# A change to a kernel

A Trainium2 kernel in raw Bass. Each change is traced through the code before it is run; then its result is given, and at the end why.

## The inputs

The reference program's inputs, by name, type and shape:

~~~text
x: float32 [384, 1024]
src: int32 [12288]
dst: int32 [12288]
edge_type_5: int32 [12288]
L0_gnn_edge_type_weights: float32 [4]
L0_gnn_wq: float32 [1024, 1024]
L0_gnn_bq: float32 [1024]
L0_gnn_wk: float32 [1024, 1024]
L0_gnn_bk: float32 [1024]
L0_gnn_wv: float32 [1024, 1024]
L0_gnn_bv: float32 [1024]
L0_gnn_wiq: float32 [1024, 1024]
L0_gnn_biq: float32 [1024]
L0_gnn_wik: float32 [1024, 1024]
L0_gnn_bik: float32 [1024]
L0_gnn_wiv: float32 [1024, 1024]
L0_gnn_biv: float32 [1024]
L0_gnn_wo: float32 [1024, 1024]
L0_gnn_bo: float32 [1024]
L0_mix_wq: float32 [1024, 1024]
L0_mix_wk: float32 [1024, 1024]
L0_mix_wv: float32 [1024, 1024]
L0_mix_wo: float32 [1024, 1024]
L0_mix_bo: float32 [1024]
L0_ffn_expert_sel: float32 [32, 1024]
L0_ffn_keys: float32 [32, 1024, 512]
L0_ffn_values: float32 [32, 512, 1024]
~~~

## The kernel

This version passes the check below. Parts that the changes do not touch are left out, as marked.

~~~python
from contextlib import ExitStack
import concourse.bass as bass
from concourse import mybir
F32 = mybir.dt.float32
FR = mybir.dt.float32r
F16 = mybir.dt.float16
I32 = mybir.dt.int32
U32 = mybir.dt.uint32
ACT = mybir.ActivationFunctionType
ALU = mybir.AluOpType
AX_X = mybir.AxisListType.X
P = 128
N = 384
NT = N // P
D = 1024
DC = D // P
H = 16
HD = D // H
E = 12288
EC = E // P
LAYERS = EC // 2
GROUPS = [0, 3, 1, 4, 2, 5]
GROUP = 16
FAR_EDGE = 1048576.0
NE = 32
ES = 512
EF = ES // P
TOPK = 4
HALF = 512
LANES = 64
SHARE = 32
WHOLE = NE // 2
FIXED = 8
LATE = NE - 4
SHARES_MAX = 44
TURNS_MAX = 1 + (SHARES_MAX + 3) // 4
SEATS = LATE + 4 * TURNS_MAX + 4
SLOTS = WHOLE + TURNS_MAX + 2
FAR = 4096.0
NOBODY = 2048.0
NEG = -1.0e30
EPS_LN = 1e-5
EPS_MIX = 1e-6
RAW = 4
SUB = 4
RING = 8
PTS = 4
PAIRS = H // 2
EARLY = 4
SPLIT_STEP = 8
STEPS = PAIRS * NT
XRING = 18
BLOCK = 4
LEAD = 3
BIAS_PIECES = 4
TABLE_AT = 6
MAGIC = 0x5F3759DF - 0x40000000 - 0x400000
PROJ = [("mq", "F"), ("mk", "T"), ("mv", "T"), ("v", "F"), ("mo", "T"), ("q", "F"), ("v2", "T"),
        ("k", "F"), ("q2", "F"), ("k2", "F"), ("o", "T")]
CHUNKS = 4 * len(PROJ)
SUBS = 2 * CHUNKS
COLS = ["bq", "bk", "bv", "biq", "bik"]
CONSTS_AT = [("ident", P), ("after", P), ("ones", P), ("pair", P), ("iota", N), ("layer", EC), ("own", 2 * NT), ("first", NE)]
N_CONST = 4
N_ROWS = 3
def plan_jobs():
# ... lines 67 to 71 left out
    for n in names:
# ... lines 73 to 78 left out
        jobs[n] = dict(set=0 if base == "mix" else at % 2, first=bank, signals=signalled, banks=banks, sub=sub, sub_end=sub + subs, kind=kind.get(base), base=base,
                       half=int(n[-1]) if n[-1].isdigit() else 0)
        bank += banks
        signalled += banks - 1 if subs else banks
# ... lines 83 to 91 left out
def gps_layer_kernel(nc, x, edges, etw, W, cols, rows, selT, keys, values, C, xt_dram, out):
# ... lines 93 to 95 left out
    with ctx:
        def sb(name, shape, dt):
            return ctx.enter_context(nc.sbuf_tensor(name, shape, dt))
        def sem(name):
            return ctx.enter_context(nc.semaphore(name))
        arena0 = (nc.sbuf_base + 31) // 32 * 32
        arena = sb("arena", [P, 3 * 6144 + 3 * 3072 + 32 + NT * N + D + 16 * D], F32)
        def at(name, shape, dt, off):
            return nc.alloc_sbuf_tensor_at(name, shape, dt, offset=arena0 + off)
        KB = 1024
        A0, A1, A2, F0, F1, F2 = 0, 24 * KB, 48 * KB, 72 * KB, 84 * KB, 96 * KB
        MASK = 108 * KB + 128
        BIV = MASK + NT * N * 4
        RAW_AT = BIV + 4 * KB
        WH_AT, WL_AT = RAW_AT + 32 * KB, RAW_AT + 48 * KB
# ... lines 111 to 142 left out
        at_place, before = list(range(XRING)), {}
# ... lines 144 to 199 left out
        plane = [nc.dram_tensor(f"plane{k}", (N * N, 1), F32).ap() for k in range(2)]
        key_dram = nc.dram_tensor("key_dram", (E, 1), F32).ap()
        plane_rows = [p.rearrange("(t p m) o -> p t (m o)", p=P, m=N) for p in plane]
        ident, after, ones = cst["ident"], cst["after"], cst["ones"]
# ... lines 204 to 221 left out
        banks = ctx.enter_context(nc.psum_tensor("ps", [P, 8, 512], F32))
# ... lines 223 to 310 left out
        def nth_split(s):
            return s + 1
        def unit_masked(u):
            return jobs["k21"]["first"] + u + 1 if u < EARLY else att_free + u + 1
        def normed_by_act(u):
            return u % (2 * NT) == 2 * NT - 1
        elu_banks = []
        def head_rows(side):
            return slice(HD * side, HD * side + HD)
        def exps(act, u):
            act.wait_ge(s_free, unit_masked(u))
            if u >= RING:
                act.wait_ge(s_t, u - RING + 1)
            nc.scalar.activation(pr[:, u % RING, :], sm[:, u % RING, :], ACT.Exp, scale=-1.0, bias=mx[:, 1, u:u + 1],
                                 accum_out=mx[:, 2, u:u + 1]).then_inc(s_e, 1)
        def attention_act(act, split_out):
            def normed(u):
                act.wait_ge(s_rv_a, u // 2 + 1)
                nc.scalar.activation(pr[:, u % RING, :], pr[:, u % RING, :], ACT.Copy, scale=mx[:, 3, u:u + 1]).then_inc(s_pa, 1)
            def turned_even(i):
                hp, n = i // NT, i % NT
                act.wait_ge(s_t, 2 * i + 1)
                if hp >= 2:
                    act.wait_ge(s_pv, hp - 1)
                nc.scalar.activation(pT[:, 2 * (hp % 2), :, n * P:(n + 1) * P],
                                     ps[4 + 2 * i % 3][:, 0:N].rearrange("p (c n) -> p c n", n=P), ACT.Copy).then_inc(s_pt, 1)
            def pair_hi(hp):
                act.wait_ge(s_pv, hp + 1)
                nc.scalar.activation(mbh[:, hp, :], ps[7][:, 0:N], ACT.Copy).then_inc(s_oh_hi, 1)
# ... lines 340 to 351 left out
        def edge_values(link):
            typ = ef[:, 2, :]
            link(nc.vector.tensor_scalar(code[:, :], typ, 0.0, w4[:, 4, 0:1], ALU.is_equal, ALU.mult))
            for k in range(1, 4):
                link(nc.vector.tensor_scalar(junk[:, 0:EC], typ, float(k), w4[:, 4, k:k + 1], ALU.is_equal, ALU.mult))
                link(nc.vector.tensor_tensor(code[:, :], code[:, :], junk[:, 0:EC], ALU.add))
        def masked(dve, u):
            dve.wait_ge(s_s, u + 1)
            if u >= RING:
                dve.wait_ge(s_e, u - RING + 1)
            nc.vector.tensor_tensor_reduce(out=sm[:, u % RING, :], in0=ps[u % 4][:, 0:N], in1=mask[:, u // 2 % NT, :], scale=-float(HD) ** -0.5,
                                           scalar=3.0e38, op0=ALU.add, op1=ALU.min, accum_out=mx[:, 1, u:u + 1])\
                .then_inc(s_free, 1)
        def inverse(dve, i):
            dve.wait_ge(s_e, 2 * i + 2)
            nc.vector.reciprocal(mx[:, 3, 2 * i:2 * i + 2], mx[:, 2, 2 * i:2 * i + 2]).then_inc(s_rv_a, 1)
        def attention_dve(dve, split_out):
            def turned_odd(i):
                hp, n = i // NT, i % NT
                dve.wait_ge(s_t, 2 * i + 2)
                if hp >= 2:
                    dve.wait_ge(s_pv, hp - 1)
                nc.vector.tensor_copy(pT[:, 2 * (hp % 2) + 1, :, n * P:(n + 1) * P],
                                      ps[4 + (2 * i + 1) % 3][:, 0:N].rearrange("p (c n) -> p c n", n=P)).then_inc(s_pto, 1)
            def pair_lo(hp):
                dve.wait_ge(s_oh_hi, hp + 1)
                nc.vector.tensor_tensor(mbl[:, hp, :], ps[7][:, 0:N], mbh[:, hp, :].bitcast(F32), ALU.subtract).then_inc(s_o, 1)
# ... lines 379 to 391 left out
        def attention_pool(pool):
            for i in range(STEPS):
                pool.wait_ge(s_rv_a, i + 1)
                for u in (2 * i, 2 * i + 1):
                    if normed_by_act(u):
                        continue
                    nc.gpsimd.tensor_scalar(pr[:, u % RING, :], pr[:, u % RING, :], mx[:, 3, u:u + 1], None, ALU.mult).then_inc(s_p, 1)
# ... lines 399 to 412 left out
            def turn(u):
                if normed_by_act(u):
                    pe.wait_ge(s_pa, u // (2 * NT) + 1)
                else:
                    pe.wait_ge(s_p, u + 1 - u // (2 * NT))
                if u >= 3:
                    pe.wait_ge((s_pto, s_pt)[u % 2], (u - 1) // 2)
                for c in range(NT):
                    last = nc.tensor.transpose(ps[4 + u % 3][:, c * P:(c + 1) * P], pr[:, u % RING, c * P:(c + 1) * P], ident[:, :])
                last.then_inc(s_t, 1)
            def values_of(hp):
                pe.wait_ge(s_pt, NT * hp + NT)
                pe.wait_ge(s_pto, NT * hp + NT)
                if hp >= 1:
                    pe.wait_ge(s_o, hp)
                for c in range(NT):
                    for side in range(2):
                        h = 2 * hp + side
                        last = nc.tensor.matmul(ps[7][head_rows(side), 0:N], v2[:, c, h * HD:(h + 1) * HD], pT[:, h % PTS, c, :],
                                                start=(c == 0), stop=(c == NT - 1))
                last.then_inc(s_pv, 1)
# ... lines 434 to 453 left out
        def bank_filled(eng, j, b):
            if b == j["banks"] - 1 and j["sub_end"] > j["sub"]:
                eng.wait_ge(s_used, j["sub_end"])
            else:
                eng.wait_ge(s_bank, j["signals"] + b + 1)
        def split_early(name):
            k = order.index(name)
            return k + 1 == len(order) or jobs[order[k + 1]]["kind"] is not None
        def load_done(c):
            return 16 * (c // RAW + 1)
        def ring_landed(c, j):
            return 16 * (loads_before[c] + 1) + 16 * j
        def spent(c):
            return before[c] // 2 + 1
        def keys_at(s):
            return 8 * s - 4 if s >= 2 else 8 * s
        def values_at(s):
            return 8 * s + 8 if s == 1 or 2 <= s < WHOLE - 1 else 4 if s == 0 else 8 * WHOLE - 4
# ... lines 472 to 488 left out
            def expert_chunks(src_ap, first_seat, c):
                e = [sp.value_load(slotx[0:1, q:q + 1], min_val=0, max_val=NE - 1) for q in (first_seat, first_seat + 1)]
                for half in range(2):
                    for side in range(2):
                        n = c + 2 * half + side
                        sp.wait_ge(s_spent, spent(n))
                        sp.dma_start(ring[at_place[n]], src_ap[bass.ds(e[side], 1), half].rearrange("a p k n -> p (a k) n"))\
                            .then_inc(s_ring[at_place[n]], 16)
            def rows_out(sp):
                for t in range(NT):
                    sp.wait_ge(s_xt, (1, 2, 4)[t])
                    sp.dma_start(xt_dram[t * P:(t + 1) * P, :], xt[:, t, :]).then_inc(s_xtd, 16)
# ... lines 501 to 561 left out
            def rows_of_keys(k):
                g = GROUP * GROUPS[k]
                pool.dma_start(key_rows[k % 3][:, :], key_dram[g * P:(g + GROUP) * P, :].rearrange("e o -> o e").to_broadcast([P, GROUP * P]))\
                    .then_inc(s_rowk[k % 3], 16)
# ... lines 566 to 611 left out
            def pool_wait(s, value):
                pool.wait_ge(s, value)
                pool.sem_inc(s_seen, 1)
            def gather(s, p, count):
                nc.gpsimd.tensor_copy(gcol[p][:, :], gidx[:, bass.ds(s, 1)]).then_inc(s_pch, 1)
                pool_wait(s_pch, count)
                nc.gpsimd.indirect_dma_start(xg, None, xt_dram, bass.IndirectOffsetOnAxis(gcol[p][:, :].bitcast(U32), 0),
                                             bounds_check=N - 1, oob_is_err=False).then_inc(s_g[p], 16)
# ... lines 620 to 642 left out
        def _(act):
# ... lines 644 to 654 left out
            def link(ins):
                chain[0] += 1
                ins.then_inc(s_ach, 1)
                act.wait_ge(s_ach, chain[0])
            def split(upto):
                for s in range(done[0], min(upto, SUBS)):
                    c = s // 2
                    act.wait_ge(s_load[c % RAW], load_done(c))
                    if s >= SUB:
                        act.wait_ge(s_used, s - SUB + 1)
                    nc.scalar.activation(wh[:, s % SUB], raw[:, c % RAW, 2 * (s % 2):2 * (s % 2) + 2, :], ACT.Copy)\
                        .then_inc(s_hi, 1)
                done[0] = max(done[0], min(upto, SUBS))
            def bank_of(j, b):
                return ps[4 * j["set"] + b]
# ... lines 670 to 676 left out
            for name in order:
# ... lines 678 to 690 left out
                if name == "o1":
                    for to, what in ((after_h, after), (ones_h, ones), (iota_h, cst["iota"][:, 0:P])):
                        nc.scalar.activation(to, what, ACT.Copy).then_inc(s_half, 1)
                    nc.scalar.activation(rank_of_lane.rearrange("p (h a b) -> p h a b", h=P // SHARE, b=BLOCK),
                                         cst["iota"][:, 0:P].rearrange("p (h b a) -> p h a b", h=P // SHARE, b=BLOCK), ACT.Copy).then_inc(s_half, 1)
                oh_ = int(name[-1]) if name[-1].isdigit() else 0
                for b in range(j["banks"]):
                    pb = bank_of(j, b)
# ... lines 699 to 725 left out
            def turned_rows(t, half):
                act.wait_ge(s_xtt, 2 * t + half + 1)
                nc.scalar.activation(xtT[:, 4 * half:4 * half + 4, t * P:(t + 1) * P],
                                     ps[turn_banks[t][half]][:, :].rearrange("p (c t) -> p c t", t=P), ACT.Copy).then_inc(s_xtc, 1)
            def parts_out(t):
                act.wait_ge(s_part, t + 1)
                nc.scalar.activation(parts[t][:, :], ps[part_banks[t]][:, 0:P], ACT.Copy).then_inc(s_parted, 1)
            def gate_exp(t):
                act.wait_ge(s_r, t + 1)
                nc.scalar.activation(gates[:, t, :], ps[logit_banks[t]][:, NE * (t % 2):NE * (t % 2) + NE], ACT.Exp, scale=-1.0).then_inc(s_ra, 1)
# ... lines 736 to 755 left out
            for t in range(NT):
                act.wait_ge(s_1h, t + 1)
                ks = slice(t * TOPK, (t + 1) * TOPK)
                nc.scalar.activation(lane1h[:, ks, :], lane1h_h[:, ks, :], ACT.Copy).then_inc(s_lane, 1)
            def x_evict(s, p):
                act.wait_ge(s_xT, s)
                nc.scalar.activation(xgT[p][:, 0:4, :], x_halves[0], ACT.Copy).then_inc(s_xa, 1)
            def h_evict(s, gate=None, shared=False):
                if shared:
                    act.wait_ge(s_spent, 4 * s + 2)
                else:
                    act.wait_ge(s_spent, (2, 6)[s] if isinstance(s, int) and s < 2 else 4 * s)
                nc.scalar.activation(hsb[:, :], ps[0][:, :], ACT.Relu, scale=tabf[:, bass.ds(s, 1)] if gate is None else gate).then_inc(s_h, 1)
            def hT_evict(s, p):
                act.wait_ge(s_hT, s + 1)
                nc.scalar.activation(hT[p][:, :, :], ps[1][:, :].rearrange("p (c t) -> p c t", t=P), ACT.Copy).then_inc(s_he, 1)
            def y_hi(s, v, first=False, after_last=0):
                act.wait_ge(s_spent, 3 + v if first else 4 * s + 5 + v - after_last)
                if not first:
                    act.wait_ge(s_put, 6 * s - 3 + 3 * v)
                nc.scalar.activation(yh[:, v, :], ps[4 + v], ACT.Copy).then_inc(s_yh, 1)
            def act_slot(s, p, first=False, x_ahead=True):
                h_evict(s + 1)
                if x_ahead:
                    x_evict(s + 2, p)
                hT_evict(s + 1, 1 - p)
                for v in range(2):
                    y_hi(s, v, first)
# ... lines 784 to 791 left out
            y_hi(0, 0, first=True)
            x_evict(1, 1)
            y_hi(0, 1, first=True)
            act.wait_ge(s_gate, 2)
            h_evict(1)
            x_evict(2, 0)
            hT_evict(1, 1)
            act_slot(1, 1)
# ... lines 800 to 807 left out
            with act.Fori(0, turns) as i:
                h_evict(i + WHOLE, shared=True)
                hT_evict(i + WHOLE, 0)
                x_evict(i + WHOLE + 1, 0)
                for v in range(2):
                    y_hi(i + WHOLE, v, after_last=2)
        @block.vector
        def _(dve):
            chain = [0]
            def link(ins):
                chain[0] += 1
                ins.then_inc(s_dch, 1)
                dve.wait_ge(s_dch, chain[0])
            done = [0]
            units = [0]
            def same_keys(u):
                k, c = u // 4, u % 4
                if c == 0:
                    dve.wait_ge(s_rowk[k % 3], 16 * (k // 3 + 1))
                for q in range(4 * c, 4 * c + 4):
                    g = GROUP * GROUPS[k] + q
                    link(nc.vector.scalar_tensor_tensor(junk[:, :], key_rows[k % 3][:, q * P:(q + 1) * P], ef[:, 3, g:g + 1],
                                                        after[:, :], ALU.is_equal, ALU.mult, accum_out=dup[:, g:g + 1]))
                if c == 3:
                    gs = slice(GROUP * GROUPS[k], GROUP * GROUPS[k] + GROUP)
                    nc.vector.scalar_tensor_tensor(idx[:, gs], dup[:, gs], FAR_EDGE, ef[:, 3, gs], ALU.mult, ALU.add).then_inc(s_idx, 1)
            def split(upto):
                for s in range(done[0], min(upto, SUBS)):
                    dve.wait_ge(s_hi, nth_split(s))
                    nc.vector.tensor_tensor(wl[:, s % SUB], raw[:, (s // 2) % RAW, 2 * (s % 2):2 * (s % 2) + 2, :],
                                            wh[:, s % SUB].bitcast(F32), ALU.subtract).then_inc(s_lo, 1)
                    if s >= jobs["mq1"]["sub_end"]:
                        for u in range(units[0], min(units[0] + (2 if s == jobs["mk0"]["sub_end"] else 1), 4 * len(GROUPS))):
                            same_keys(u)
                            units[0] += 1
                done[0] = max(done[0], min(upto, SUBS))
            def row_stats(t, k):
                link(nc.vector.bn_stats(stats[:, t, k, :], acc[:, t, k * 512:(k + 1) * 512]))
# ... lines 846 to 875 left out
            for name in order:
                j = jobs[name]
                if name == "att":
                    attention_dve(dve, lambda: split(jobs["o0"]["sub_end"]))
                    continue
                half = int(name[-1]) if name[-1].isdigit() else 0
                base = j["base"]
                if name == "mq0":
# ... lines 884 to 966 left out
                        link(nc.vector.reciprocal(inv, den))
                        last = nc.vector.tensor_tensor(mixed[:, half, 3 * b * P:(3 * b + n) * P].rearrange("p (c k e) -> p c k e", k=2, e=HD),
                                                       view[:, :, 0:P].rearrange("p c (k e) -> p c k e", k=2),
                                                       inv.rearrange("p (c k) -> p c k", k=2)[:, :, :, None].to_broadcast([P, n, 2, HD]), ALU.mult)
                        last.then_inc(s_free, 1)
                        dve.wait_ge(s_free, j["first"] + b + 1)
                if name == "k1":
                    dve.wait_ge(s_plane, 32)
                    for t in range(NT):
                        link(nc.vector.tensor_single_scalar(is_late[:, :], late[:, t, :], 0.0, ALU.is_ge))
                        link(nc.vector.copy_predicated(mask[:, t, :], is_late[:, :].bitcast(U32), late[:, t, :]))
                if name == "o0":
                    for t in range(NT):
                        dve.wait_ge(s_free, j["first"] + t + 1 + att_units)
                        row_stats(t, 0)
                    link(nc.vector.tensor_scalar(lane_less.rearrange("p (g a b) -> p g a b", g=LANES // SHARE, b=BLOCK),
                                                 cst["iota"][:, 0:LANES].rearrange("p (g b a) -> p g a b", g=LANES // SHARE, b=BLOCK),
                                                 -float(LANES), None, ALU.add))
                    nc.vector.tensor_reduce(stack[:, :], ident.rearrange("p (q e) -> p e q", e=NE), AX_X, ALU.add).then_inc(s_stack, 1)
                    nc.vector.tensor_scalar(token, cst["own"][:, NT:2 * NT], NOBODY - FAR, None, ALU.add).then_inc(s_token, 1)
                if name == "o1":
                    dve.wait_ge(s_free, j["first"] + j["banks"] + att_units)
            rv = [0]
            def step(ins):
                rv[0] += 1
                ins.then_inc(s_rv, 1)
            def steps_done():
                dve.wait_ge(s_rv, rv[0])
            def rlink(ins):
                step(ins)
                steps_done()
            iota = cst["iota"]
            def four(a, inner):
                return a.to_broadcast([P, NT, TOPK, inner])
            def sigmoid(t0, t1):
                dve.wait_ge(s_ra, t1 + 1)
                rlink(nc.vector.tensor_scalar(gates[:, t0:t1, :], gates[:, t0:t1, :], 1.0, None, ALU.add))
                rlink(nc.vector.reciprocal(gates[:, t0:t1, :], gates[:, t0:t1, :]))
                for t in range(t0, t1):
                    step(nc.vector.max(m8[:, t, :], gates[:, t, :]))
                steps_done()
            def choose(t0, t1):
                for t in range(t0, t1):
                    step(nc.vector.max_index(i8[:, t, :], m8[:, t, :], gates[:, t, :]))
                steps_done()
                rlink(nc.vector.tensor_copy(i8f[:, t0:t1, :], i8[:, t0:t1, :]))
                rlink(nc.vector.tensor_tensor(oh[:, t0:t1, :, :], iota[:, None, None, 0:NE].to_broadcast([P, t1 - t0, TOPK, NE]),
                                              i8f[:, t0:t1, 0:TOPK, None].to_broadcast([P, t1 - t0, TOPK, NE]), ALU.is_equal))
                nc.vector.tensor_reduce(member[:, t0:t1, :], oh[:, t0:t1, :, :].rearrange("p t k e -> p t e k"), AX_X, ALU.max).then_inc(s_mem, t1 - t0)
            def lanes_of_pair0(t0, t1, made):
                dve.wait_ge(s_rank01, made)
                rlink(nc.vector.scalar_tensor_tensor(rank01[:, t0:t1, :], member[:, t0:t1, 0:2], -float(LANES),
                                                     ps[1][:, 2 * t0:2 * t1].rearrange("p (t h) -> p t h", h=2), ALU.mult, ALU.add))
                nc.vector.tensor_tensor(pair0[:, t0:t1, :].rearrange("p t (h r) -> p t h r", r=LANES),
                                        lane_less[:, None, None, :].to_broadcast([P, t1 - t0, 2, LANES]),
                                        rank01[:, t0:t1, :, None].to_broadcast([P, t1 - t0, 2, LANES]), ALU.is_equal).then_inc(s_pair0, 1)
            sigmoid(0, 2)
            choose(0, 2)
            lanes_of_pair0(0, 2, 1)
            sigmoid(2, 3)
            choose(2, 3)
            lanes_of_pair0(2, 3, 2)
            dve.wait_ge(s_r, NT + 1)
            dve.wait_ge(s_zero, 1)
            dve.wait_ge(s_movable, 1)
            ranks = ps[7][:, 0:NT * NE].rearrange("p (t e) -> p t e", e=NE)
            tot = ps[6][:, 0:NE]
            movable, zero, seat, over32 = [small[:, k, :] for k in (0, 2, 4, 6)]
            big, bigs, back, left, more, mores, early32, offset, middle = [small[:, k, :] for k in (1, 3, 5, 7, 8, 9, 10, 11, 12)]
            def tiles(row):
                return row[:, None, :].to_broadcast([P, NT, NE])
            rlink(nc.vector.scalar_tensor_tensor(big, tot, LANES + 0.5, movable, ALU.is_gt, ALU.mult))
            rlink(nc.vector.tensor_tensor_scan(bigs, big, zero, 0.0, ALU.add, ALU.add))
            step(nc.vector.tensor_scalar(back, bigs, bigs[:, NE - 1:NE], float(NE - 1), ALU.subtract, ALU.add))
            step(nc.vector.tensor_tensor(seat, iota[:, 0:NE], bigs, ALU.subtract))
            steps_done()
            rlink(nc.vector.copy_predicated(seat, big.bitcast(U32), back))
            rlink(nc.vector.tensor_scalar(over32, seat, LATE - 0.5, float(SHARE), ALU.is_ge, ALU.mult))
            dve.wait_ge(s_r, NT + 2)
            step(nc.vector.scalar_tensor_tensor(rank[:, :, :], tiles(seat), float(LANES), ranks, ALU.mult, ALU.add))
            step(nc.vector.tensor_tensor(left, tot, over32, ALU.subtract))
            step(nc.vector.tensor_tensor(beyond[:, :, :], ranks, tiles(over32), ALU.subtract))
            step(nc.vector.tensor_scalar(middle, seat, -float(SHARE), float(LANES * NE - LANES - SHARE * LATE), ALU.mult, ALU.add))
            steps_done()
            leftover = left.bitcast(I32)
            step(nc.vector.tensor_scalar(more.bitcast(I32), left, -float(LANES - SHARE + 1), 0.0, ALU.add, ALU.max))
            step(nc.vector.scalar_tensor_tensor(middle, over32, SHARE / 2.0, middle, ALU.is_gt, ALU.mult))
            steps_done()
            step(nc.vector.tensor_single_scalar(leftover, more.bitcast(I32), 5, ALU.logical_shift_right))
            step(nc.vector.scalar_tensor_tensor(further[:, :, :], ranks, LANES - 0.5, tiles(middle), ALU.is_gt, ALU.mult))
            steps_done()
            step(nc.vector.tensor_copy(more, leftover))
            step(nc.vector.tensor_tensor(rank[:, :, :], rank[:, :, :], further[:, :, :], ALU.add))
            steps_done()
            step(nc.vector.tensor_tensor_scan(mores, more, zero, 0.0, ALU.add, ALU.add))
            step(nc.vector.scalar_tensor_tensor(early32, seat, -float(LANES), over32, ALU.mult, ALU.subtract))
            steps_done()
            step(nc.vector.tensor_tensor(offset, mores, more, ALU.subtract))
            step(nc.vector.tensor_tensor(early32, early32, middle, ALU.subtract))
            steps_done()
            rlink(nc.vector.scalar_tensor_tensor(offset, offset, float(SHARE), early32, ALU.mult, ALU.add))
            rlink(nc.vector.tensor_scalar(offset, offset, float(LANES * NE + 4 * SHARE - LANES), None, ALU.add))
            rlink(nc.vector.scalar_tensor_tensor(beyond[:, :, :], beyond[:, :, :], LANES - 0.5, tiles(offset), ALU.is_gt, ALU.mult))
            rlink(nc.vector.tensor_tensor(rank[:, :, :], rank[:, :, :], beyond[:, :, :], ALU.add))
            rlink(nc.vector.tensor_tensor(picked[:, :, :, :], oh[:, :, :, :], four(rank[:, :, None, :], NE), ALU.mult))
            rlink(nc.vector.tensor_reduce(pos[:, 0, :], picked[:, :, :, :].rearrange("p t k e -> p (t k) e"), AX_X, ALU.add))
            posi = pos[:, 3, :].bitcast(I32)
            rlink(nc.vector.tensor_copy(posi, pos[:, 0, :]))
            step(nc.vector.tensor_single_scalar(pos[:, 1, :].bitcast(I32), posi, P - 1, ALU.bitwise_and))
            step(nc.vector.tensor_single_scalar(pos[:, 2, :].bitcast(I32), posi, 7, ALU.logical_shift_right))
            steps_done()
            step(nc.vector.tensor_copy(pos_h[:, 0, :], pos[:, 1, :].bitcast(I32)))
            step(nc.vector.tensor_copy(pos_h[:, 1, :], pos[:, 2, :].bitcast(I32)))
            steps_done()
            dve.wait_ge(s_half, 4)
            slot_h = pos_h[:, 1, :].rearrange("p (t k) -> p t k", k=TOPK)
            nc.vector.tensor_tensor(inslot_h[:, :, :, :], four(iota_h[:, None, None, 0:SLOTS], SLOTS), four(slot_h[:, :, :, None], SLOTS),
                                    ALU.is_equal).then_inc(s_in, 1)
            for t in range(NT):
                ks = slice(t * TOPK, (t + 1) * TOPK)
                nc.vector.tensor_tensor(lane1h_h[:, ks, :], rank_of_lane[:, None, :].to_broadcast([P, TOPK, P]),
                                        pos_h[:, 0, ks, None].to_broadcast([P, TOPK, P]), ALU.is_equal).then_inc(s_1h, 1)
            dve.wait_ge(s_r, NT + 3)
            nc.vector.tensor_scalar(gidx[:, :], ps[5][:, 0:SLOTS], -1.0, NOBODY, ALU.mult, ALU.add).then_inc(s_tab, 1)
            step(nc.vector.tensor_scalar(tokf[:, :], ps[5][:, 0:SLOTS], -1.0, NOBODY, ALU.mult, ALU.add))
            nc.vector.tensor_tensor(slot1h[:, :, :, :], inslot_h[:, :, :, :], four(m8[:, :, 0:TOPK, None], SLOTS), ALU.mult).then_inc(s_gate, 1)
            rlink(nc.vector.tensor_scalar(slots[:, :], mores[:, NE - 1:NE], 7.0, None, ALU.add))
            dve.wait_ge(s_first, 3)
            seats = iota[:, 0:NE, None].to_broadcast([P, NE, NE])
            step(nc.vector.tensor_tensor(cmp_seat[:, :, :], seat[:, None, :].to_broadcast([P, NE, NE]), seats, ALU.is_equal))
            step(nc.vector.tensor_tensor(cmp[:, :, :], mores[:, None, :].to_broadcast([P, SEATS - NE, NE]),
                                         iota[:, 0:SEATS - NE, None].to_broadcast([P, SEATS - NE, NE]), ALU.is_le))
            steps_done()
            step(nc.vector.tensor_tensor(cmp_seat[:, :, :], cmp_seat[:, :, :], iota[:, None, 0:NE].to_broadcast([P, NE, NE]), ALU.mult))
            step(nc.vector.tensor_reduce(expert_of[:, NE:SEATS], cmp[:, :, :], AX_X, ALU.add))
            steps_done()
            rlink(nc.vector.tensor_reduce(expert_of[:, 0:NE], cmp_seat[:, :, :], AX_X, ALU.add))
            rlink(nc.vector.tensor_scalar(slotx[:, :], expert_of[:, :], float(NE - 1), None, ALU.min))
            nc.vector.tensor_single_scalar(slots[:, :], slots[:, :], 2, ALU.logical_shift_right).then_inc(s_slots, 1)
            dve.wait_ge(s_slots, 1)
            def x_evict(s, p):
                dve.wait_ge(s_xT, s)
                nc.vector.tensor_copy(xgT[p][:, 4:8, :], x_halves[1]).then_inc(s_xd, 1)
            def place_of(s, p):
                nc.vector.tensor_scalar(place[p][:, :], iota[:, :], tokf[:, bass.ds(s, 1)], None, ALU.is_equal).then_inc(s_place, 1)
            def y_lo(s, v):
                dve.wait_ge(s_yh, 2 * s + v + 1)
                nc.vector.tensor_tensor(yl[:, v, :], ps[4 + v], yh[:, v, :].bitcast(F32), ALU.subtract).then_inc(s_yl, 1)
            def y_add(s, g, bank):
                dve.wait_ge(s_put, 6 * s + g + 1)
                rows_of = acc[:, g % NT, g // NT * HALF:(g // NT + 1) * HALF]
                nc.vector.tensor_tensor(rows_of, ps[bank], rows_of, ALU.add).then_inc(s_add, 1)
            def dve_slot(s, p, x_ahead=True):
                for g in range(6):
                    y_add(s - 1, g, put_banks[g])
                if x_ahead:
                    x_evict(s + 2, p)
                place_of(s, p)
                for v in range(2):
                    y_lo(s, v)
            dve.wait_ge(s_r, NT + 4)
            nc.vector.tensor_copy(tabf[:, :], ps[6][:, 0:SLOTS]).then_inc(s_gate, 1)
            place_of(0, 0)
            y_lo(0, 0)
            x_evict(1, 1)
            y_lo(0, 1)
            x_evict(2, 0)
            dve_slot(1, 1)
            with dve.Fori(1, WHOLE // 2 - 1) as j:
                for p in range(2):
                    dve_slot(2 * j + p, p)
            dve_slot(WHOLE - 2, 0)
            dve_slot(WHOLE - 1, 0, x_ahead=False)
            turns = dve.value_load(slots[0:1, 0:1], min_val=1, max_val=TURNS_MAX)
            with dve.Fori(0, turns) as i:
                for g in range(6):
                    y_add(i + WHOLE - 1, g, put_banks[g])
                x_evict(i + WHOLE + 1, 0)
                place_of(i + WHOLE, 0)
                for v in range(2):
                    y_lo(i + WHOLE, v)
            for g in range(6):
                y_add(turns + WHOLE - 1, g, end_banks[g])
        @block.tensor
        def _(pe):
            def mm3(o, ah, al, bh_, bl_, start, stop):
                nc.tensor.matmul(o, ah, bh_, start=start, stop=False)
                nc.tensor.matmul(o, ah, bl_, start=False, stop=False)
                return nc.tensor.matmul(o, al, bh_, start=False, stop=stop)
            def keep_turning(count):
                for _ in range(count):
                    nc.tensor.transpose(ps[7][:, 0:P], ident, ident)
            def keep_warm(count):
                for _ in range(count):
                    nc.tensor.matmul(ps[0][:, :], ones_h, after_h[:, None, :].to_broadcast([P, 4, P]), start=True, stop=True)
            src_of = {"mq": (xnh, xnl), "mk": (xnh, xnl), "mv": (xnh, xnl), "v": (xnh, xnl), "q": (xnh, xnl), "k": (xnh, xnl),
                      "mo": (mbh, mbl), "v2": (mah, mal), "q2": (mbh, mbl), "k2": (mah, mal), "o": (mbh, mbl)}
            needs = {"mo": "mT", "v2": "v", "q2": "q", "k2": "k", "mq": "xT"}
            end = {n: jobs[n]["first"] + jobs[n]["banks"] for n in order}
            pe.wait_ge(s_ident, 16)
            def out_part(i0, i1):
                j = jobs["o0"]
                for i in range(i0, i1):
                    s = j["sub"] + i // 2
                    if i == 0:
                        pe.wait_ge(s_free, j["free"] + att_units)
                    pe.wait_ge(s_o, i + 1)
                    pe.wait_ge(s_lo, nth_split(s))
                    for b in range(NT):
                        bs = slice(b * P, (b + 1) * P)
                        last = mm3(ps[4 * j["set"] + b][:, :], mbh[:, i, bs], mbl[:, i, bs], wh[:, s % SUB, i % 2, :], wl[:, s % SUB, i % 2, :],
                                   i == 0, i == DC - 1)
                        if i == DC - 1 and b < NT - 1:
                            last.then_inc(s_bank, 1)
                    if i % 2 == 1:
                        last.then_inc(s_used, 1)
            def mix_tile(t):
                j = jobs[f"mix{t}"]
                if t == 0:
                    pe.wait_ge(s_free, end["lin"])
                else:
                    pe.wait_ge(s_free, end[f"mix{t - 1}"])
                for c in range(DC):
                    to = ps[4 * j["set"] + c // 3]
                    last = nc.tensor.matmul(to[:, (c % 3) * (P + 2):(c % 3 + 1) * (P + 2)], mq[:, c, t * P:(t + 1) * P],
                                            kvks[:, c, :], start=True, stop=True)
                    if c % 3 == 2 or c == DC - 1:
                        last.then_inc(s_bank, 1)
            for name in order:
                j = jobs[name]
                if name == "xT1":
                    continue
                if name == "xT0":
                    keep_turning(24)
                    pe.wait_ge(s_key, 1)
                    nc.tensor.transpose(ps[0][0:EC, 0:P], ef[:, 3, :], ident).then_inc(s_keyt, 1)
                    keep_turning(16)
                    pe.wait_ge(s_keyc, 1)
                    for t in range(NT):
                        pe.wait_ge(s_xn, t + 1)
                        for o in range(DC):
                            last = nc.tensor.transpose(ps[o][:, t * P:(t + 1) * P], xn[:, t, o * P:(o + 1) * P], ident)
                            if t == NT - 1:
                                last.then_inc(s_bank, 1)
                    continue
                if name == "att":
                    attention_pe(pe, out_part)
                    continue
                if name in ("mix1", "mix2"):
                    continue
                if name == "o0":
                    continue
                half = int(name[-1]) if name[-1].isdigit() else 0
                base = j["base"]
                shift = att_units if name in ("o0", "o1") else 0
                bankwise = j["kind"] is not None and not name.startswith("o")
                if j["free"] and not bankwise:
                    pe.wait_ge(s_free, j["free"] + shift)
                bk = [ps[4 * j["set"] + b] for b in range(4)]
                if base == "mT":
                    pe.wait_ge(s_free, end["mix2"])
                    for t in range(NT):
                        for b in range(4):
                            o = 4 * half + b
                            last = nc.tensor.transpose(bk[b][:, t * P:(t + 1) * P], mixed[:, t, o * P:(o + 1) * P], ident[:, :])
                            if t == NT - 1:
                                last.then_inc(s_bank, 1)
                elif name == "lin":
                    pe.wait_ge(s_const, 16 * N_CONST)
                    pe.wait_ge(s_free, end["mv0"])
                    for c in range(DC):
                        if c == DC // 2:
                            pe.wait_ge(s_free, end["mv1"])
                        for t in range(NT):
                            last = nc.tensor.matmul(bk[c // 3][:, (c % 3) * (P + 1):(c % 3 + 1) * (P + 1)], mk[:, t, c * P:(c + 1) * P],
                                                    mv[:, t, c, :], start=(t == 0), stop=(t == NT - 1))
                        if c % 3 == 2 or c == DC - 1:
                            last.then_inc(s_bank, 1)
                elif base == "mix":
                    mix_tile(0)
                elif name == "o1":
                    for b in range(NT):
                        bs = slice(b * P, (b + 1) * P)
                        for q in range(4):
                            s = j["sub"] + q
                            if b == 0:
                                pe.wait_ge(s_lo, nth_split(s))
                            for kb in range(2):
                                i = 2 * q + kb
                                last = mm3(bk[b][:, :], mbh[:, i, bs], mbl[:, i, bs], wh[:, s % SUB, kb, :], wl[:, s % SUB, kb, :],
                                           i == 0, i == DC - 1)
                                if i == DC - 1 and b < NT - 1:
                                    last.then_inc(s_bank, 1)
                            if b == NT - 1:
                                last.then_inc(s_used, 1)
                else:
                    xh, xl = src_of[base]
                    for q in range(4):
                        s = j["sub"] + q
                        if name == "v1" and q in (1, 2):
                            mix_tile(q)
                        if base in needs and half == 0:
                            made_by = jobs[needs[base] + str(q // 2)]
                            pe.wait_ge(s_free, made_by["first"] + 2 * (q % 2) + 2)
                        if name == "k21" and q == 3:
                            for i in range(EARLY // 2):
                                scores(pe, i)
                        pe.wait_ge(s_lo, nth_split(s))
                        for kb in range(2):
                            i = 2 * q + kb
                            first, fin = q == 0 and kb == 0, q == 3 and kb == 1
                            for b in range(j["banks"]):
                                if first and bankwise and j["free"]:
                                    pe.wait_ge(s_free, j["bank_free"][b])
                                if j["kind"] == "F":
                                    bs = slice(b * P, (b + 1) * P)
                                    last = mm3(bk[b][:, 0:N], wh[:, s % SUB, kb, bs], wl[:, s % SUB, kb, bs],
                                               xh[:, i, :], xl[:, i, :], first, fin)
                                else:
                                    bs = slice(b * P, (b + 1) * P)
                                    last = mm3(bk[b][:, :], xh[:, i, bs], xl[:, i, bs],
                                               wh[:, s % SUB, kb, :], wl[:, s % SUB, kb, :], first, fin)
# ... lines 1289 to 1291 left out
            def turn_rows(t, half):
                for b in range(4):
                    last = nc.tensor.transpose(ps[turn_banks[t][half]][:, b * P:(b + 1) * P], xt[:, t, (4 * half + b) * P:(4 * half + b + 1) * P],
                                               ident[:, :])
                last.then_inc(s_xtt, 1)
            def logit_parts(t):
                for c in range(0, DC, 4):
                    pe.wait_ge(s_xtc, 2 * t + c // 4 + 1)
                    for q in range(4):
                        last = nc.tensor.matmul(ps[part_banks[t]][NE * q:NE * q + NE, 0:P], sel[:, c + q, :], xtT[:, c + q, t * P:(t + 1) * P],
                                                start=(c == 0), stop=(c == DC - 4))
                last.then_inc(s_part, 1)
            def logits(t):
                pe.wait_ge(s_parted, t + 1)
                pe.wait_ge(s_stack, 1)
                col0 = NE * (t % 2)
                nc.tensor.matmul(ps[logit_banks[t]][:, col0:col0 + NE], parts[t][:, :], stack[:, :], start=True, stop=True).then_inc(s_r, 1)
            pe.wait_ge(s_free, o1_done)
            for t in range(2):
                pe.wait_ge(s_xt, t + 1)
                for half in range(2):
                    turn_rows(t, half)
            pe.wait_ge(s_free, o1_done + 1)
            logit_parts(0)
            logits(0)
            logit_parts(1)
            pe.wait_ge(s_ra, 2)
            logits(1)
            pe.wait_ge(s_half, 3)
            keep_warm(2)
            pe.wait_ge(s_xt, NT)
            turn_rows(2, 0)
            pe.wait_ge(s_xt, NT + 1)
            turn_rows(2, 1)
            logit_parts(2)
            pe.wait_ge(s_mem, 2)
            nc.tensor.matmul(ps[1][:, 0:2], after_h, member[:, 0, 0:2], start=True, stop=True)
            nc.tensor.matmul(ps[1][:, 2:4], ones_h, member[:, 0, 0:2], start=True, stop=False)
            nc.tensor.matmul(ps[1][:, 2:4], after_h, member[:, 1, 0:2], start=False, stop=True).then_inc(s_rank01, 1)
            logits(2)
            keep_warm(2)
            zero_h = small[:, 2, :].bitcast(F16)
            pe.wait_ge(s_zero, 1)
            for half in range(2):
                nc.tensor.matmul(x_halves[half][:, :, :], ones_h, zero_h[:, None, :].to_broadcast([P, 8, HD]), start=True, stop=False)
            def tokens_of_pair0(t):
                for c in range(DC):
                    last = nc.tensor.matmul(x_halves[c // 4][:, c % 4, :], xt[:, t, c * P:(c + 1) * P], pair0[:, t, :],
                                            start=False, stop=(t == NT - 1 and c % 4 == 3))
                    if t == NT - 1 and c % 4 == 3:
                        last.then_inc(s_first, 1)
            pe.wait_ge(s_pair0, 1)
            tokens_of_pair0(0)
            pe.wait_ge(s_mem, NT)
            for t, counted in ((0, ones_h), (1, ones_h), (2, after_h)):
                last = nc.tensor.matmul(ps[1][:, 4:6], counted, member[:, t, 0:2], start=(t == 0), stop=(t == NT - 1))
            last.then_inc(s_rank01, 1)
            for t in range(NT):
                last = nc.tensor.matmul(ps[6][:, 0:NE], ones_h, member[:, t, :], start=(t == 0), stop=(t == NT - 1))
            last.then_inc(s_r, 1)
            nc.tensor.matmul(ps[7][:, 0:NT * NE], after_h, member[:, :, :].rearrange("p t e -> p (t e)"), start=True, stop=False)
            for t in range(1, NT):
                last = nc.tensor.matmul(ps[7][:, t * NE:NT * NE], ones_h, member[:, t - 1, None, :].to_broadcast([P, NT - t, NE]),
                                        start=False, stop=(t == NT - 1))
            last.then_inc(s_r, 1)
            tokens_of_pair0(1)
            pe.wait_ge(s_pair0, 2)
            tokens_of_pair0(2)
            for t in range(NT):
                last = nc.tensor.matmul(ps[1][:, 8:10], pair0[:, t, :], gates[:, t, 0:2], start=(t == 0), stop=(t == NT - 1))
            last.then_inc(s_first, 1)
            def token_table():
                for q in range(NT * TOPK):
                    if q % TOPK == 0:
                        pe.wait_ge(s_1s, q // TOPK + 1)
                        pe.wait_ge(s_1h, q // TOPK + 1)
                    last = nc.tensor.matmul(ps[5][:, 0:SLOTS], lane1h_h[:, q, :], slot1h_h[:, q // TOPK, q % TOPK, :],
                                            start=(q == 0), stop=(q == NT * TOPK - 1))
                last.then_inc(s_r, 1)
            def gate_table():
                pe.wait_ge(s_lane, NT)
                pe.wait_ge(s_gate, 1)
                for q in range(NT * TOPK):
                    last = nc.tensor.matmul(ps[6][:, 0:SLOTS], lane1h[:, q, :], slot1h[:, q // TOPK, q % TOPK, :],
                                            start=(q == 0), stop=(q == NT * TOPK - 1))
                last.then_inc(s_r, 1)
            def two_experts(c, to, what, k, kc, first, fin):
                for side in range(2):
                    half = slice(LANES * side, LANES * side + LANES)
                    if kc == 0:
                        pe.wait_ge(s_ring[at_place[c + side]], ring_landed(c + side, 0))
                    last = nc.tensor.matmul(to[half, :], what[:, k, half], ring[at_place[c + side]][:, kc, :], start=first, stop=fin)
                if kc == 3:
                    last.then_inc(s_spent, 1)
            def shared(places, to, what, half, i, first, fin):
                for k in range(4):
                    for q in range(4):
                        n = places[q] + 2 * half
                        lanes = slice(SHARE * q, SHARE * q + SHARE)
                        if k == 0:
                            pe.wait_ge(s_ring[at_place[n]], ring_landed(n, i))
                        last = nc.tensor.matmul(to[lanes, :], what[:, k, lanes], ring[at_place[n]][:, k, :],
                                                start=(first and k == 0), stop=(fin and k == 3))
                last.then_inc(s_spent, 1)
            def shared_slot(i):
                s = i + WHOLE
                pe.wait_ge(s_xa, s + 2)
                pe.wait_ge(s_h, s)
                shared(share_keys, ps[0], xgT[0][:, 0:4], 0, i, True, False)
                pe.wait_ge(s_xd, s)
                shared(share_keys, ps[0], xgT[0][:, 4:8], 1, i, False, True)
                put_block(s - 1, 0)
                h_T(s)
                x_T(s + 1, 1, 16 * i + 16 * (WHOLE // 2) + 16)
                pe.wait_ge(s_he, s + 1)
                for v in range(2):
                    pe.wait_ge(s_add, 6 * s - 3 + v)
                    shared(share_values, ps[4 + v], hT[0], v, i, True, True)
            def put(s, g, p, bank):
                v, t = g // NT, g % NT
                if g == 0:
                    pe.wait_ge(s_place, s + 1)
                if t == 0:
                    pe.wait_ge(s_yl, 2 * s + v + 1)
                to = place[p][:, t * P:(t + 1) * P]
                nc.tensor.matmul(ps[bank], to, yh[:, v, :], start=True, stop=False)
                nc.tensor.matmul(ps[bank], to, yl[:, v, :], start=False, stop=True).then_inc(s_put, 1)
            def put_block(s, p, where=put_banks):
                for g in range(6):
                    if g in (0, 1) and (not isinstance(s, int) or s >= 1):
                        pe.wait_ge(s_add, 6 * s - 1 + g)
                    if g >= 4:
                        pe.wait_ge(s_add, 6 * s - 3 + g)
                    put(s, g, p, where[g])
            def do_keys(s, p):
                if isinstance(s, int) and s == 0:
                    pe.wait_ge(s_xa, 1)
                else:
                    pe.wait_ge(s_xa, s + 2)
                    pe.wait_ge(s_h, s)
                for k in range(DC):
                    if k == DC // 2:
                        if isinstance(s, int) and s == 0:
                            pe.wait_ge(s_xa, 2)
                        else:
                            pe.wait_ge(s_xd, s)
                    if k == TABLE_AT and isinstance(s, int) and s == 0:
                        token_table()
                    two_experts(keys_at(s) + 2 * (k // 4), ps[0], xgT[p], k, k % 4, k == 0, k == DC - 1)
            def do_values(s, p, v):
                if v == 0:
                    pe.wait_ge(s_he, s + 1)
                if not isinstance(s, int) or s >= 1:
                    pe.wait_ge(s_add, 6 * s - 3 + v)
                for k in range(EF):
                    two_experts(values_at(s) + 2 * v, ps[4 + v], hT[p], k, k, k == 0, k == EF - 1)
            def x_T(s, p, landed):
                pe.wait_ge(s_g[p], landed)
                pe.wait_ge(s_xa, s + 1)
                if not isinstance(s, int) or s >= 2:
                    pe.wait_ge(s_xd, s - 1)
                for b in range(DC):
                    last = nc.tensor.transpose(ps[2 + b // 4][:, (b % 4) * P:(b % 4 + 1) * P], xg[:, b * P:(b + 1) * P], ident[:, :])
                last.then_inc(s_xT, 1)
            def h_T(s):
                pe.wait_ge(s_h, s + 1)
                if not isinstance(s, int) or s >= 1:
                    pe.wait_ge(s_he, s)
                for b in range(EF):
                    last = nc.tensor.transpose(ps[1][:, b * P:(b + 1) * P], hsb[:, b * P:(b + 1) * P], ident[:, :])
                last.then_inc(s_hT, 1)
            def pe_slot(s, p):
                do_keys(s + 1, 1 - p)
                put_block(s - 1, 1 - p)
                x_T(s + 2, p, 16 * ((s + 3) // 2))
                h_T(s + 1)
                for v in range(2):
                    do_values(s, p, v)
            do_keys(0, 0)
            gate_table()
            h_T(0)
            do_values(0, 0, 0)
            x_T(1, 1, 16)
            do_values(0, 0, 1)
            do_keys(1, 1)
            x_T(2, 0, 16)
            h_T(1)
            for s in range(1, WHOLE - 1):
                pe_slot(s, s % 2)
            put_block(WHOLE - 2, 0)
            for v in range(2):
                do_values(WHOLE - 1, 1, v)
            pe.wait_ge(s_slots, 1)
            turns = pe.value_load(slots[0:1, 0:1], min_val=1, max_val=TURNS_MAX)
            with pe.Fori(0, turns) as i:
                shared_slot(i)
            put_block(turns + WHOLE - 1, 0, end_banks)
def kernel(**inputs):
    import numpy as _np
    import concourse.bacc as _bacc
    from concourse import mybir as _mybir
    from concourse.bass_utils import run_bass_kernel_spmd as _run
    nc = _bacc.Bacc("TRN2", target_bir_lowering=False, num_devices=1)
    arrays = {}
    def given(name, a):
        a = _np.ascontiguousarray(a)
        arrays["in_" + name] = a
        return nc.dram_tensor("in_" + name, a.shape, _mybir.dt.from_np(a.dtype), kind="ExternalInput").ap()
    a = {k: _np.asarray(v) for k, v in inputs.items()}
    def edge_layout(v):
        return v.reshape(EC, P).T
    def weight_layout(w):
        return w.T.reshape(2, 4, P, 2, HALF).transpose(3, 0, 2, 1, 4).reshape(4, P, 4, HALF)
    gnn, mix, ffn = "L0_gnn_", "L0_mix_", "L0_ffn_"
    names = {"mq": mix + "wq", "mk": mix + "wk", "mv": mix + "wv", "mo": mix + "wo", "q": gnn + "wq", "k": gnn + "wk",
             "v": gnn + "wv", "q2": gnn + "wiq", "k2": gnn + "wik", "v2": gnn + "wiv", "o": gnn + "wo"}
    W = {n: given("w_" + n, weight_layout(a[names[n]])) for n, _ in PROJ}
    cols = given("cols", _np.stack([a[gnn + n].reshape(DC, P).T for n in COLS], axis=1))
    rows = {n: given("row_" + n, a[k].reshape(1, D)) for n, k in (("bo", gnn + "bo"), ("mbo", mix + "bo"), ("biv", gnn + "biv"))}
    selT = given("sel", a[ffn + "expert_sel"].reshape(NE, DC, P).transpose(2, 1, 0))
    keys = given("keys", a[ffn + "keys"].reshape(NE, 2, 4, P, ES).transpose(0, 1, 3, 2, 4))
    values = given("values", a[ffn + "values"].reshape(NE, EF, P, 2, HALF).transpose(0, 3, 2, 1, 4))
    f4 = _np.float32
    p = _np.arange(P)
    tok = _np.arange(NT)[None, :] * P + p[:, None]
    consts = {
        "ident": _np.eye(P), "after": p[None, :] > p[:, None], "ones": _np.ones((P, P)),
        "pair": (p[None, :] // HD) == (p[:, None] // HD), "iota": _np.tile(_np.arange(N), (P, 1)),
        "layer": _np.tile(4 * (_np.arange(EC) % LAYERS) + 32, (P, 1)), "own": _np.concatenate([tok, FAR - tok], axis=1),
        "first": _np.tile(P * _np.arange(NE), (P, 1)),
    }
    C = {"all": given("c_all", _np.concatenate([_np.asarray(consts[n]).astype(f4) for n, _ in CONSTS_AT], axis=1))}
    C["iotah"] = given("c_iotah", consts["iota"].astype(_np.float16))
    xt_dram = nc.dram_tensor("xt_dram", (N, D), F32).ap()
    out = nc.dram_tensor("out_dram", (N, D), F32, kind="ExternalOutput").ap()
    gps_layer_kernel(nc, given("x", a["x"]), given("edges", _np.stack([edge_layout(a[n]) for n in ("src", "dst", "edge_type_5")], axis=1)),
                     given("etw", a[gnn + "edge_type_weights"].reshape(1, 4)),
                     W, cols, rows, selT, keys, values, C, xt_dram, out)
    r = _run(nc, [arrays], core_ids=[0])
    return r.results[0]["out_dram"]
~~~

## The check

Each version is built for the chip and then run in the instruction-level simulator with its race detector on. The run must end, and the outputs must be finite and agree with the reference within bounds. A version can fail by a data race, a semaphore race, a deadlock, NaN or inf, wrong values, a read of memory that it has not written, or a refusal by the build. The simulator fills memory that was never written with NaN and refuses most reads of bytes that still belong to an earlier tile.

## Change 1, to the kernel above

~~~diff
--- before.py
+++ after.py
@@ -1462,23 +1462,23 @@
                 last.then_inc(s_hT, 1)
             def pe_slot(s, p):
                 do_keys(s + 1, 1 - p)
-                put_block(s - 1, 1 - p)
                 x_T(s + 2, p, 16 * ((s + 3) // 2))
                 h_T(s + 1)
                 for v in range(2):
                     do_values(s, p, v)
+                put_block(s, p)
             do_keys(0, 0)
             gate_table()
             h_T(0)
             do_values(0, 0, 0)
             x_T(1, 1, 16)
             do_values(0, 0, 1)
+            put_block(0, 0)
             do_keys(1, 1)
             x_T(2, 0, 16)
             h_T(1)
             for s in range(1, WHOLE - 1):
                 pe_slot(s, s % 2)
-            put_block(WHOLE - 2, 0)
             for v in range(2):
                 do_values(WHOLE - 1, 1, v)
             pe.wait_ge(s_slots, 1)
~~~

### Trace

1. Hunk by hunk.
   - `pe_slot` loses `put_block(s - 1, 1 - p)` after `do_keys` and gains `put_block(s, p)` after both `do_values`. This touches `place`, `yh`, `yl`, the put banks, and waits on `s_place`, `s_yl`, `s_add`; it increments `s_put`.
   - The prologue gains `put_block(0, 0)` between `do_values(0, 0, 1)` and `do_keys(1, 1)`.
   - `put_block(WHOLE - 2, 0)` after the loop is removed.

2. Count of blocks. Before: slots s = 1..14 put blocks 0..13, then block 14 after the loop, then 15 in `shared_slot(0)`. After: block 0 in the prologue, and blocks 1..14 in slots 1..14. Each block is still put once, in the same order, so `s_put` still reaches 6*s + g + 1 at the same put.

3. Which `place` buffer? The old call used 1 - p for s - 1, which is (s - 1) % 2. The new one uses s % 2 for s. The vector engine writes `dve_slot(1, 1)`, then `dve_slot(2 * j + p, p)`, then `dve_slot(WHOLE - 2, 0)`. Block 14 reads place[0], as written. `place_of(15, 0)` overwrites it only after six `y_add(14, g)`, each waiting on `s_put`. The indices agree.

4. Banks of the puts. The `put_banks` table is not printed. `do_values(s, p, v)` waits `6 * s - 3 + v`, which is add g = 2 + v of block s - 1; `put_block` makes g = 0, 1 wait for adds 4, 5 of the previous block and g = 4, 5 for adds 0, 1 of its own. This fits g = 2, 3 sharing the value banks, and 0/4 and 1/5 sharing two others. The reuse waits travel with the block.

5. Middle trip, s = 5. The tensor engine runs `do_keys(6, 0)`, `x_T(7, 1, 64)`, `h_T(6)`, `do_values(5, 1, v)`, then `put_block(5, 1)`. Put g = 0 needs `s_place` 6, `s_yl` 11 and `s_add` 29. `dve_slot(5)` does `y_add(4, 0..5)` (reaching 30), `x_evict(7, 1)` on `s_xT` 7 (already issued), `place_of(5)`, `y_lo(5, 0)` and `y_lo(5, 1)`. Put g = 4 needs `s_add` 31, from `y_add(5, 0)`, the first act of `dve_slot(6)`, which needs only `s_put` 31. Does a cycle form here? No: everything `dve_slot(5)` needs is issued ahead of block 5.

6. First trip: the prologue. The new order is `do_values(0, 0, 0)`, `x_T(1, 1, 16)`, `do_values(0, 0, 1)`, `put_block(0, 0)`, `do_keys(1, 1)`, `x_T(2, 0, 16)`. For s = 0 the guard `isinstance(s, int)` with `s >= 1` skips the g = 0, 1 waits. Puts 0..3 need `s_place` 1 and `s_yl` 1, 2. The vector engine runs `place_of(0, 0)`, `y_lo(0, 0)`, `x_evict(1, 1)` on `s_xT` 1, and `y_lo(0, 1)`; all of these can proceed, so `s_put` reaches 4.

7. Put g = 4 of block 0. The line `if g >= 4: pe.wait_ge(s_add, 6 * s - 3 + g)` has no guard for s = 0, so it demands `s_add` 1. Who raises it? The printed increment is `y_add`, and `y_add(0, 0)` is first in `dve_slot(1, 1)`. Just before it stands `x_evict(2, 0)`, with `dve.wait_ge(s_xT, s)`, s = 2.

8. Who raises `s_xT` to 2? `x_T(2, 0, 16)` on the tensor engine, after `put_block(0, 0)` and `do_keys(1, 1)`. Only `x_T(1, 1, 16)` has been issued, so `s_xT` is 1. The tensor queue waits for `s_add` 1; the vector queue waits for `s_xT` 2. The Trainium skill describes each engine as having its own instruction stream and synchronising through semaphores; a wait standing in a stream holds what follows it there. TensorE's pull-ahead covers only weight loads, so the transposes of `x_T(2)` cannot pass.

9. Can the scalar engine break the cycle? After `y_hi(0, 1, first=True)` it waits `s_gate` 2, then `h_evict(1)` waits `s_spent` 6, which needs `do_keys(1, 1)`. It is stuck too. The previous order escaped because block 0 came inside `pe_slot(1)`, after `x_T(2, 0, 16)`.

10. An earlier fault? Put 0 may write bank 6 (`put_banks` unseen), which the `tabf` copy reads. `place_of(0, 0)` follows that copy in the same vector queue, stated as strict FIFO, and put 0 waits for its `s_place`; no race found there.

11. The cycle of steps 7 and 8 rests on program order and constants, so it occurs on every schedule, at the fifth put of block 0. Later slots are sound but never reached. The forecast is a hang.

Verdict before the run: it deadlocks (chance of passing: 2 in 100).

### Result

The version deadlocked.

~~~text
DeadlockException: Deadlock detected!
simulate(): machine quiescent with 30 timeline(s) still parked — deadlock:
  core 0 I-2051: parked on SemWait { wait: SyncWait { sync_type: semaphore, id: 197, ant_name: Some("s_xT"), wait_mode: sem_ge_reg, wait_value: None, wait_reg: Some("Pool_tmp_2039") }, receive_overhead_ns: 8 }
  core 0 I-2870: parked on SemWait { wait: SyncWait { sync_type: semaphore, id: 127, ant_name: Some("s_spent"), wait_mode: sem_ge_imm, wait_value: Some(6), wait_reg: None }, receive_overhead_ns: 8 }
  core 0 I-4296: parked on SemWait { wait: SyncWait { sync_type: semaphore, id: 197, ant_name: Some("s_xT"), wait_mode: sem_ge_imm, wait_value: Some(2), wait_reg: None }, receive_overhead_ns: 7 }
[cut]
~~~

## Trying a fix

Steps 7 to 9 found it. The printed part shows I-4296 parked on `s_xT` 2, the wait of vector `x_evict(2, 0)`, and I-2870 on `s_spent` 6, that of scalar `h_evict(1)`. The tensor engine's own line, expected on `s_add` 1, is not among the printed ones, since the message is cut.

~~~diff
--- before.py
+++ after.py
@@ -1474,8 +1474,8 @@
             x_T(1, 1, 16)
             do_values(0, 0, 1)
-            put_block(0, 0)
             do_keys(1, 1)
             x_T(2, 0, 16)
             h_T(1)
+            put_block(0, 0)
             for s in range(1, WHOLE - 1):
                 pe_slot(s, s % 2)
~~~

`x_T(2, 0, 16)` now raises `s_xT` to 2 before block 0, so `y_add(0, 0)` can supply `s_add` 1. `h_T(1)` waits for `s_h` 2, and `h_evict(1)` follows `s_gate` 2, so the `tabf` read of bank 6 stays ordered before the puts. Block totals and buffer indices stay. Later slots issue `x_T(s + 2, ...)` ahead of block s. The main risk is a left-out wait, on Pool or on the scalar engine, and it looks small. Chance of passing: 92 in 100.

The patched version passed the check.

The run confirms that the hang is gone and that blocks 1 to 14 work behind their own values in the simulator; the patched version was not run on a chip. The patch cures the cycle. It gives up block 0's place ahead of `do_keys(1, 1)`; the wait behind `h_T(1)` is more than the cycle needs. Issuing `x_T(2, 0, 16)` and then `put_block(0, 0)`, both ahead of `do_keys(1, 1)`, would keep that place and also break this cycle; it is untested, and it rests on left-out Pool lines.

## Why change 1 failed

The deciding rule, from the code, is that a wait holds its engine's later instructions, so a wait must not stand ahead of work that its own release needs. Before the change `do_keys(1, 1)`, `x_T(2, 0, 16)` and `h_T(1)` all preceded block 0, so the unguarded wait at g = 4 was harmless at s = 0. A chip would hang too: the Trainium skill's hang guide lists an unsatisfiable set of semaphore waits as a cause.

The trace in hindsight. The forecast of a hang was right. Steps 7 and 8 decided it, and step 9's scalar wait agrees with the message. Step 4 inferred the put banks, and step 10's bank 6 is conditional; both rest on the left-out `put_banks`. Step 11's "Later slots are sound" was traced by hand only for s = 5; the patched version, which keeps the new put order in slots 1 to 14, now supports it in the simulator.

To carry over. When a block of work with its waits is moved earlier in one engine's stream, evaluate each wait at the first trip as well as at a middle one, and check that the engine raising it is not held, directly or through another engine, ahead of that increment by something the moved block now precedes.
